# A change to a kernel

A Trainium2 kernel in Tile for eight cores. Each change is traced through the code before it is run; then its result is given, and at the end why.

## The inputs

From the reference program:

~~~python
kernel_name = 'mk_macaron_d1_jaxref_r8_d34b66'
~~~

The reference program's inputs, by name, type and shape, before any split over the cores:

~~~text
L0_attn_hidden_states: bfloat16 [1, 2048, 512]
L0_attn_Wq: bfloat16 [4096, 512]
L0_attn_Wk: bfloat16 [1024, 512]
L0_attn_Wv: bfloat16 [1024, 512]
L0_attn_Wo: bfloat16 [512, 4096]
L0_attn_Wg: bfloat16 [4096, 512]
L0_attn_Win: bfloat16 [32, 512]
L0_attn_dt_bias: bfloat16 [32]
L0_attn_A_log_bias: bfloat16 [32]
L0_attn_gnorm_w: bfloat16 [128]
L0_ffn_router_weight: bfloat16 [64, 512]
L0_ffn_router_bias: bfloat16 [64]
L0_ffn_expert_bias: bfloat16 [64, 512]
~~~

## The kernel

This version passes the check below.

~~~python
import numpy as np
import ml_dtypes
import concourse.bass as bass
import concourse.tile as tile
from concourse import mybir
BF = mybir.dt.bfloat16
F32 = mybir.dt.float32
ACT = mybir.ActivationFunctionType
ALU = mybir.AluOpType
PSUM = bass.MemoryType.PSUM
DRAM = bass.MemoryType.DRAM
GROUPS = [list(range(8))]
CORES = ("core_a", "core_b", "hbm")
P = 128
HID = 512
L = 2048
NCH = 16
NH = 4
def input_shard_spec():
    return {
        "L0_attn_Wq": (CORES, None),
        "L0_attn_Wk": (CORES, None),
        "L0_attn_Wv": (CORES, None),
        "L0_attn_Wg": (CORES, None),
        "L0_attn_Win": (CORES, None),
        "L0_attn_dt_bias": (CORES,),
        "L0_attn_A_log_bias": (CORES,),
        "L0_attn_Wo": (None, CORES),
    }
def _tables():
    inv = 1.0 / 10000.0 ** (np.arange(0, P, 2, dtype=np.float32) / P)
    ang = np.arange(L, dtype=np.float32)[None, :] * inv.astype(np.float32)[:, None]
    cos = np.concatenate([np.cos(ang), np.cos(ang)], 0)
    sin = np.concatenate([-np.sin(ang), np.sin(ang)], 0)
    idx = np.arange(P)
    b16 = lambda a: np.ascontiguousarray(a.astype(ml_dtypes.bfloat16))
    sel = np.zeros((P, 8, P), np.float32)
    for n in range(8):
        for s in range(8):
            for t in range(16):
                sel[s * 16 + t, n, n * 16 + t] = 1.0
    return dict(
        cs=b16(np.stack([cos, sin], 1)),
        ident=b16(np.eye(P)),
        ident32=np.eye(P, dtype=np.float32),
        ones=b16(np.full((P, P), 1.0 / P)),
        sel=b16(sel),
        tri=(idx[:, None] <= idx[None, :]).astype(np.float32),
        one32=np.ones((P, P), np.float32),
        mask=np.where(idx[None, :] >= idx[:, None], 0.0, -1e30).astype(np.float32),
    )
def kernel(tc: tile.TileContext, ins: dict, outs: list) -> None:
    from contextlib import ExitStack
    nc = tc.nc
    out = outs[0]
    x_d = ins["L0_attn_hidden_states"]
    with ExitStack() as es:
        const = es.enter_context(tc.tile_pool(name="const", bufs=1))
        big = es.enter_context(tc.tile_pool(name="big", bufs=1))
        work = es.enter_context(tc.tile_pool(name="work", bufs=2))
        small = es.enter_context(tc.tile_pool(name="small", bufs=4))
        psum = es.enter_context(tc.tile_pool(name="psum", bufs=1, space=PSUM))
        dram = es.enter_context(tc.tile_pool(name="dram", bufs=1, space=DRAM))
        def pst(tag, bufs, shape=(P, 512), dt=F32):
            return psum.tile(list(shape), dt, name="ps_" + tag, tag=tag, bufs=bufs)
        nc.scalar.preload_act_table_set("natural_log_exp_and_others")
        pid = nc.sync.partition_id()
        xv = x_d.rearrange("o (a n r t) h -> (o r) a n t h", a=2, n=8, r=8, t=16)
        xb = []
        for a in range(2):
            t = big.tile([P, HID], BF, name=f"xb{a}")
            nc.sync.dma_start(
                out=t[:],
                in_=xv[bass.ds(pid, 1), a].rearrange("o n t h -> (o n) t h"),
            )
            xb.append(t)
        tab = _tables()
        def load_const(name, dt):
            arr = tab[name]
            d = nc.inline_tensor(arr, name=f"c_{name}")
            t = const.tile(list(arr.shape), dt, name=name)
            nc.gpsimd.dma_start(out=t[:], in_=d[:])
            return t
        ident = load_const("ident", BF)
        rw = const.tile([64, HID], BF, name="rw")
        nc.sync.dma_start(out=rw[:], in_=ins["L0_ffn_router_weight"][:, :])
        eb = const.tile([64, HID], BF, name="eb")
        nc.sync.dma_start(out=eb[:], in_=ins["L0_ffn_expert_bias"][:, :])
        rb = const.tile([1, 64], BF, name="rb")
        nc.sync.dma_start(out=rb[:], in_=ins["L0_ffn_router_bias"][:].unsqueeze(0))
        onesrow = const.tile([1, P], BF, name="onesrow")
        nc.vector.memset(onesrow[:], 1.0)
        eps = const.tile([P, 1], F32, name="eps")
        nc.vector.memset(eps[:], 1e-5)
        def load_w(key, rows):
            nt = rows // P
            tag = {"Wq": "ktok", "Wg": "vtok", "Wo": "gate"}.get(key, "raw_" + key)
            t = big.tile([P, nt, HID], BF, name="raw_" + key, tag=tag, bufs=4 if tag == "gate" else 1)
            nc.sync.dma_start(
                out=t[:], in_=ins["L0_attn_" + key].rearrange("(a p) h -> p a h", p=P)
            )
            return t
        win = const.tile([NH, HID], BF, name="raw_Win")
        nc.sync.dma_start(out=win[:], in_=ins["L0_attn_Win"][:, :])
        wv = load_w("Wv", 128)
        wk = load_w("Wk", 128)
        wg = load_w("Wg", 512)
        wq = load_w("Wq", 512)
        wo = load_w("Wo", 512)
        dtb = const.tile([P, NH], BF, name="dtb")
        nc.sync.dma_start(out=dtb[:], in_=ins["L0_attn_dt_bias"][:].partition_broadcast(P))
        alog = const.tile([P, NH], BF, name="alog")
        nc.sync.dma_start(
            out=alog[:], in_=ins["L0_attn_A_log_bias"][:].partition_broadcast(P)
        )
        gw = const.tile([P, 1], BF, name="gw")
        nc.sync.dma_start(out=gw[:], in_=ins["L0_attn_gnorm_w"][:].unsqueeze(1))
        tri = load_const("tri", F32)
        one32 = load_const("one32", F32)
        ident32 = load_const("ident32", F32)
        mask = load_const("mask", F32)
        ones = load_const("ones", BF)
        cs_t = load_const("cs", BF)
        sel = load_const("sel", BF)
        rwT = const.tile([P, 4, 64], BF, name="rwT")
        pt = pst("proj", 2, (P, 4, 64), BF)
        for kt in range(4):
            nc.tensor.transpose(pt[:, kt, :], rw[:, kt * P : (kt + 1) * P], ident[:64, :64])
        nc.vector.tensor_copy(rwT[:], pt[:])
        def ln_stats(src, nm):
            st = small.tile([P, 6], F32, name="st", tag="st")
            nc.vector.bn_stats(st[:], src)
            mv = small.tile([P, 2], F32, name="mv", tag="mv")
            nc.vector.bn_aggr(mv[:], st[:])
            rs = small.tile([P, 1], F32, name="rs", tag="rs")
            nc.scalar.activation(rs[:], mv[:, 1:2], ACT.Ln, bias=eps[:])
            nc.scalar.activation(rs[:], rs[:], ACT.Exp, scale=-0.5)
            return mv, rs
        def normed_T(src, mv, rs, dst):
            h = work.tile([P, HID], BF, name="h", tag="h")
            nc.vector.tensor_scalar(
                h[:], src, mv[:, 0:1], rs[:], op0=ALU.subtract, op1=ALU.mult
            )
            p = pst("proj", 2, (P, 4, P), BF)
            for kt in range(4):
                nc.tensor.transpose(p[:, kt, :], h[:, kt * P : (kt + 1) * P], ident[:])
            nc.vector.tensor_copy(dst, p[:])
        def ffn(src, dst):
            for _ in ffn_steps(src, dst):
                pass
        def ffn_steps(src, dst):
            mv, rs = ln_stats(src, "f")
            yield
            hT = work.tile([P, 4, P], BF, name="hT", tag="hT")
            normed_T(src, mv, rs, hT[:])
            pl = pst("proj", 2, (P, 64))
            for kt in range(4):
                nc.tensor.matmul(pl[:], hT[:, kt, :], rwT[:, kt, :], start=kt == 0, stop=False)
            nc.tensor.matmul(pl[:], onesrow[:], rb[:], start=False, stop=True)
            m8 = small.tile([P, 8], F32, name="m8", tag="m8")
            nc.vector.max(m8[:], pl[:])
            nm = small.tile([P, 1], F32, name="nm", tag="nm")
            nc.vector.tensor_scalar(nm[:], m8[:, 0:1], -1.0, None, op0=ALU.mult)
            ex = small.tile([P, 64], F32, name="ex", tag="ex")
            z = small.tile([P, 1], F32, name="z", tag="z")
            nc.scalar.activation(ex[:], pl[:], ACT.Exp, bias=nm[:], accum_out=z[:])
            yield
            w = small.tile([P, 64], BF, name="w", tag="w")
            ws = small.tile([P, 1], F32, name="ws", tag="ws")
            nc.vector.scalar_tensor_tensor(
                w[:], pl[:], m8[:, 7:8], ex[:], op0=ALU.is_ge, op1=ALU.mult, accum_out=ws[:]
            )
            pw = pst("proj", 2, (64, P), BF)
            nc.tensor.transpose(pw[:], w[:], ident[:])
            wT = small.tile([64, P], BF, name="wT", tag="wT")
            nc.vector.tensor_copy(wT[:], pw[:])
            pm = pst("proj", 2)
            nc.tensor.matmul(pm[:], wT[:], eb[:], start=True, stop=True)
            s2 = small.tile([P, 1], F32, name="s2", tag="s2")
            nc.vector.tensor_scalar(z[:], z[:], 2.0, None, op0=ALU.mult)
            nc.vector.reciprocal(s2[:], z[:])
            u = small.tile([P, 1], F32, name="u", tag="u")
            nc.vector.scalar_tensor_tensor(
                u[:], ws[:], s2[:], rs[:], op0=ALU.mult, op1=ALU.mult
            )
            c = small.tile([P, 1], F32, name="c", tag="c")
            nc.vector.tensor_scalar(c[:], mv[:, 0:1], u[:], -1.0, op0=ALU.mult, op1=ALU.mult)
            nc.vector.tensor_scalar(u[:], u[:], 1.0, None, op0=ALU.add)
            t = work.tile([P, HID], F32, name="t", tag="fft", bufs=1)
            nc.vector.tensor_scalar(t[:], src, u[:], c[:], op0=ALU.mult, op1=ALU.add)
            nc.vector.scalar_tensor_tensor(
                dst, pm[:], s2[:], t[:], op0=ALU.mult, op1=ALU.add
            )
        def exchange(cc, k, dst, src, pattern, repeat):
            kw = dict(repeat=pattern) if repeat else dict(rearrange=pattern)
            inc = cc.remote_dma_broadcast_einops(dst, src, remote_sem=cc.sems[k], **kw)
            cc.wait_inc(cc.sems[k], inc, acquire=[dst])
        x1 = []
        every = []
        evs = [big.tile([P, 8, 4, P], BF, name=f"ev{a}", tag=f"ev{a}") for a in range(2)]
        cc1 = es.enter_context(ExitStack())
        ccg = cc1.enter_context(
            tc.collective(replica_groups=GROUPS, shared_outs=[e[:] for e in evs], sems=2)
        )
        for a in range(2):
            t = big.tile([P, HID], F32, name=f"x1_{a}")
            ffn(xb[a][:], t[:])
            x1.append(t)
            mv, rs = ln_stats(t[:], "n")
            hn = work.tile([P, 4, P], BF, name="hn", tag="hn")
            normed_T(t[:], mv, rs, hn[:])
            ev = evs[a]
            exchange(ccg, a, ev[:], hn[:], "R p k f -> S p R k f", True)
            hc = big.tile([P, 4, 8, P], BF, name=f"hc{a}")
            for kt in range(4):
                nc.vector.tensor_copy(
                    hc[:, kt].rearrange("p n (r t) -> p n r t", r=8),
                    ev[:, :, kt, :].rearrange("p r (n t) -> p n r t", n=8),
                )
            every.append(hc)
        cc1.close()
        recv = [big.tile([P, 8, HID], BF, name=f"recv{a}") for a in range(2)]
        fin = [big.tile([P, 8, HID], BF, name=f"fin{a}", tag=f"ev{a}") for a in range(2)]
        cc = es.enter_context(
            tc.collective(
                replica_groups=GROUPS,
                shared_outs=[t[:] for t in recv + fin],
                sems=10,
            )
        )
        def wT4(dst, srcs, scale=None):
            p = pst("proj", 2, (P, 4, P), BF)
            for i, s in enumerate(srcs):
                nc.tensor.transpose(p[:, i, :], s, ident[:])
            if scale is None:
                nc.scalar.copy(dst, p[:])
            else:
                nc.vector.tensor_scalar(dst, p[:], scale, None, op0=ALU.mult)
        sl = lambda i: slice(i * P, (i + 1) * P)
        wvT = const.tile([P, 4, 132], BF, name="wvT")
        wT4(wvT[:, :, 0:P], [wv[:, 0, sl(k)] for k in range(4)])
        pw_ = pst("proj", 2, (P, 4, NH), BF)
        for kt in range(4):
            nc.tensor.transpose(pw_[:, kt, :], win[:, sl(kt)], ident[:NH, :NH])
        nc.vector.tensor_copy(wvT[:, :, P : P + NH], pw_[:])
        wkT = const.tile([P, 4, P], BF, name="wkT")
        wT4(wkT[:], [wk[:, 0, sl(k)] for k in range(4)])
        wgT = const.tile([P, NH, 4, P], BF, name="wgT")
        wqT = const.tile([P, NH, 4, P], BF, name="wqT")
        woT = const.tile([P, NH, HID], BF, name="woT")
        for h in range(NH):
            wT4(wgT[:, h], [wg[:, h, sl(k)] for k in range(4)])
        for h in range(NH):
            wT4(wqT[:, h], [wq[:, h, sl(k)] for k in range(4)])
        gw32 = const.tile([P, 1], F32, name="gw32")
        nc.vector.tensor_copy(gw32[:], gw[:])
        for h in range(NH):
            wT4(
                woT[:, h, :].rearrange("p (a b) -> p a b", a=4),
                [wo[:, k, sl(h)] for k in range(4)],
                gw32[:],
            )
        nA = const.tile([P, NH], F32, name="nA")
        nc.scalar.activation(nA[:], alog[:], ACT.Exp)
        nc.vector.tensor_scalar(nA[:], nA[:], -1.0, None, op0=ALU.mult)
        gate, qT, qe, vw, dec = {}, {}, {}, {}, {}
        ktok = big.tile([P, NCH, P], BF, name="ktok", tag="ktok")
        vtok = big.tile([P, NCH, P], BF, name="vtok", tag="vtok")
        bcol = big.tile([P, NCH, NH], F32, name="bcol")
        cdec = big.tile([P, NCH, NH], F32, name="cdec")
        wcol = big.tile([P, NCH, NH], F32, name="wcol")
        def grp(g, kt):
            n0 = (g % 2) * 4
            return every[g // 2][:, kt, n0 : n0 + 4, :]
        def v_dt(half):
            ev = every[half]
            zt = small.tile([P, 8, NH], F32, name="zt", tag="zt", bufs=2)
            for n2 in range(4):
                p = pst("proj", 2, (P, 2, 256))
                for j in range(2):
                    n = n2 * 2 + j
                    for kt in range(4):
                        nc.tensor.matmul(
                            p[:, j, 0:132],
                            ev[:, kt, n, :],
                            wvT[:, kt, :],
                            start=kt == 0,
                            stop=kt == 3,
                        )
                c0 = half * 8 + n2 * 2
                nc.scalar.copy(vtok[:, c0 : c0 + 2, :], p[:, :, 0:P])
                nc.vector.tensor_tensor(
                    zt[:, n2 * 2 : n2 * 2 + 2, :],
                    p[:, :, P : P + NH],
                    dtb[:].unsqueeze(1).broadcast_to([P, 2, NH]),
                    op=ALU.add,
                )
            yield
            s32 = lambda nm: small.tile([P, 8, NH], F32, name=nm, tag=nm, bufs=2)
            na = s32("na")
            nc.vector.scalar_tensor_tensor(
                na[:], zt[:], -1.0, zt[:], op0=ALU.mult, op1=ALU.min
            )
            nc.scalar.activation(na[:], na[:], ACT.Exp)
            nc.scalar.activation(na[:], na[:], ACT.Ln, bias=1.0)
            dt = s32("dt")
            nc.vector.scalar_tensor_tensor(
                dt[:], zt[:], 0.0, na[:], op0=ALU.max, op1=ALU.add
            )
            g = s32("g")
            nc.vector.tensor_tensor(
                g[:], dt[:], nA[:].unsqueeze(1).broadcast_to([P, 8, NH]), op=ALU.mult
            )
            pg = pst("proj", 2, (P, 2, 32))
            gf = g[:].rearrange("p a b -> p (a b)")
            nc.tensor.matmul(pg[:, 0, :], tri[:], gf, start=True, stop=True)
            nc.tensor.matmul(pg[:, 1, :], one32[:], gf, start=True, stop=True)
            G = s32("G")
            Gf = G[:].rearrange("p a b -> p (a b)")
            nc.vector.tensor_copy(Gf, pg[:, 0, :])
            hs = slice(half * 8, half * 8 + 8)
            nc.scalar.activation(
                cdec[:, hs, :].rearrange("p a b -> p (a b)"), pg[:, 1, :], ACT.Exp
            )
            nc.vector.tensor_scalar(dt[:], dt[:], 1e-18, None, op0=ALU.max)
            nc.scalar.activation(dt[:], dt[:], ACT.Ln)
            nc.vector.tensor_tensor(bcol[:, hs, :], dt[:], G[:], op=ALU.subtract)
            wl = s32("wl")
            nc.vector.tensor_tensor(
                wl[:].rearrange("p a b -> p (a b)"),
                pg[:, 1, :],
                bcol[:, hs, :].rearrange("p a b -> p (a b)"),
                op=ALU.add,
            )
            nc.scalar.activation(wcol[:, hs, :], wl[:], ACT.Exp)
            pr = pst("proj", 2, (32, P))
            nc.tensor.transpose(pr[:], Gf, ident32[:])
            grow = small.tile([32, P], F32, name="grow", tag="grow", bufs=2)
            nc.vector.tensor_copy(grow[:], pr[:])
            erow = small.tile([32, P], BF, name="erow", tag="erow", bufs=2)
            nc.scalar.activation(erow[:], pr[:], ACT.Exp)
            gd = dram.tile([32, P], F32, name=f"gd{half}")
            ed = dram.tile([32, P], BF, name=f"ed{half}")
            nc.sync.dma_start(out=gd[:], in_=grow[:])
            nc.sync.dma_start(out=ed[:], in_=erow[:])
            gb[half] = (gd, ed)
        def bcast(c, gd, ed):
            rs = slice((c % 8) * 4, (c % 8) * 4 + 8)
            Gb = work.tile([P, 8 * P], F32, name="Gb", tag="Gb")
            eGb = work.tile([P, 8 * P], BF, name="eGb", tag="eGb")
            nc.sync.dma_start(
                out=Gb[:], in_=gd[rs, :].rearrange("a b -> (a b)").partition_broadcast(P)
            )
            nc.sync.dma_start(
                out=eGb[:], in_=ed[rs, :].rearrange("a b -> (a b)").partition_broadcast(P)
            )
            v = lambda t: t[:].rearrange("p (n h i) -> p n h i", n=2, h=NH)
            return v(Gb), v(eGb)
        def gates(g):
            gate[g] = big.tile([P, NH, 512], BF, name="gate", tag="gate", bufs=4)
            for h in range(NH):
                p = pst("proj", 2)
                for kt in range(4):
                    nc.tensor.matmul(
                        p[:], wgT[:, h, kt, :], grp(g, kt), start=kt == 0, stop=kt == 3
                    )
                nc.scalar.activation(
                    gate[g][:, h, :], p[:], ACT.Silu
                )
        def qk_steps(g):
            qT[g] = big.tile([P, NH + 1, 512], BF, name="qT", tag="qT", bufs=3)
            gs = slice(g * 512, (g + 1) * 512)
            for hs in ((0, 4), (1, 2), (3,)):
                nh = len(hs)
                raw = work.tile([P, 2, 512], BF, name="raw", tag="raw", bufs=3)
                sw = work.tile([P, 2, 512], BF, name="sw", tag="sw", bufs=3)
                for j, h in enumerate(hs):
                    p = pst("proj", 2)
                    for kt in range(4):
                        w = wkT[:, kt, :] if h == 4 else wqT[:, h, kt, :]
                        nc.tensor.matmul(p[:], w, grp(g, kt), start=kt == 0, stop=kt == 3)
                    nc.scalar.copy(raw[:, j, :], p[:])
                nc.sync.dma_start(out=sw[0:64, 0:nh], in_=raw[64:128, 0:nh])
                nc.sync.dma_start(out=sw[64:128, 0:nh], in_=raw[0:64, 0:nh])
                bc = lambda i: cs_t[:, i, gs].unsqueeze(1).broadcast_to([P, nh, 512])
                st = hs[1] - hs[0] if nh == 2 else 1
                dst = qT[g][:, hs[0] : hs[-1] + 1 : st, :]
                nc.vector.tensor_tensor(raw[:, 0:nh], raw[:, 0:nh], bc(0), op=ALU.mult)
                nc.vector.tensor_tensor(sw[:, 0:nh], sw[:, 0:nh], bc(1), op=ALU.mult)
                nc.vector.tensor_tensor(dst, raw[:, 0:nh], sw[:, 0:nh], op=ALU.add)
                if 4 in hs:
                    p = pst("proj", 2, (P, 4, P), BF)
                    for j in range(4):
                        nc.tensor.transpose(p[:, j, :], qT[g][:, NH, sl(j)], ident[:])
                    nc.vector.tensor_copy(ktok[:, g * 4 : g * 4 + 4, :], p[:])
                yield
        def decays(c, Gb, eGb):
            n = c % 2
            gm = work.tile([P, NH, P], F32, name="gm", tag="gm")
            nc.gpsimd.tensor_tensor(
                gm[:], Gb[:, n], mask[:].unsqueeze(1).broadcast_to([P, NH, P]), op=ALU.add
            )
            dec[c] = big.tile([P, NH, P], BF, name="dec", tag="dec", bufs=6)
            vw[c] = big.tile([P, NH, P], BF, name="vw", tag="vw", bufs=4)
            for h in range(NH):
                nc.scalar.activation(
                    dec[c][:, h, :], gm[:, h, :], ACT.Exp, bias=bcol[:, c, h : h + 1]
                )
            nc.gpsimd.tensor_tensor(
                vw[c][:],
                vtok[:, c, :].unsqueeze(1).broadcast_to([P, NH, P]),
                wcol[:, c, :].unsqueeze(2).broadcast_to([P, NH, P]),
                op=ALU.mult,
            )
        state = {}
        def scores(c):
            cs = sl(c % 4)
            qt = qT[c // 4]
            ps = pst("s", 1, (P, NH, P))
            nc.tensor.matmul(ps[:], qt[:, NH, cs], qt[:, 0:NH, cs], start=True, stop=True)
            sd = work.tile([P, NH, P], BF, name="sd", tag="sd")
            nc.vector.tensor_tensor(sd[:], ps[:], dec[c][:], op=ALU.mult)
            state["sd", c] = sd
            if c > 0:
                qe[c] = big.tile([P, NH, P], BF, name="qe", tag="qe", bufs=4)
                nc.vector.tensor_tensor(
                    qe[c][:],
                    qT[c // 4][:, 0:NH, sl(c % 4)],
                    bb[c // 2][1][:, c % 2],
                    op=ALU.mult,
                )
        def yout(c):
            cs = sl(c % 4)
            py = pst("y", 2, (P, NH, P))
            nc.tensor.matmul(
                py[:], vtok[:, c, :], state.pop(("sd", c))[:], start=True, stop=c == 0
            )
            if c > 0:
                sb = state["S"]
                for h in range(NH):
                    nc.tensor.matmul(
                        py[:, h, :], sb[:, h, :], qe[c][:, h, :], start=False, stop=h == NH - 1
                    )
            if c < NCH - 1:
                pc = pst("c", 1, (P, NH, P))
                nc.tensor.matmul(pc[:], ktok[:, c, :], vw[c][:], start=True, stop=True)
                sb = work.tile([P, NH, P], BF, name="sb", tag="sb")
                if c == 0:
                    nc.vector.tensor_copy(sb[:], pc[:])
                else:
                    for h in range(NH):
                        nc.vector.scalar_tensor_tensor(
                            sb[:, h, :],
                            state["S"][:, h, :],
                            cdec[:, c, h : h + 1],
                            pc[:, h, :],
                            op0=ALU.mult,
                            op1=ALU.add,
                        )
                state["S"] = sb
            sq = work.tile([P, NH, P], BF, name="sq", tag="sq")
            nc.scalar.activation(sq[:], py[:], ACT.Square)
            yg = work.tile([P, NH, P], BF, name="yg", tag="yg")
            nc.vector.tensor_tensor(yg[:], py[:], gate[c // 4][:, :, cs], op=ALU.mult)
            pss = pst("ss", 1, (P, NH, P))
            nc.tensor.matmul(pss[:], ones[:], sq[:], start=True, stop=True)
            state["y", c] = (yg, pss)
        def norm(c):
            yg, pss = state.pop(("y", c))
            lt = work.tile([P, NH, P], F32, name="lt", tag="lt", bufs=1)
            nc.scalar.activation(lt[:], pss[:], ACT.Ln, bias=eps[:])
            rr = work.tile([P, NH, P], BF, name="rr", tag="rr")
            nc.scalar.activation(rr[:], lt[:], ACT.Exp, scale=-0.5)
            nc.vector.tensor_tensor(yg[:], yg[:], rr[:], op=ALU.mult)
            state["yn", c] = yg
        def proj_out(c):
            yg = state.pop(("yn", c))
            po = pst("o", 1)
            for h in range(NH):
                nc.tensor.matmul(
                    po[:], yg[:, h, :], woT[:, h, :], start=h == 0, stop=h == NH - 1
                )
            if c % 2 == 0:
                state["o"] = work.tile([P, 2, HID], BF, name="ob", tag="ob")
            ob = state["o"]
            nc.scalar.copy(ob[:, c % 2, :], po[:])
            if c % 2 == 1:
                n = c % 8
                exchange(
                    cc,
                    c // 2,
                    recv[c // 8][:, n - 1 : n + 1, :],
                    ob[:],
                    "R (S t) c f -> S (R t) c f",
                    False,
                )
        ov = out.rearrange("o (a n r t) h -> (o a) n t r h", a=2, n=8, r=8, t=16)
        def finish_steps(a):
            pa = pst("proj", 2)
            for n in range(8):
                nc.tensor.matmul(pa[:], sel[:, n, :], recv[a][:, n, :], start=n == 0, stop=n == 7)
            x2 = work.tile([P, HID], F32, name="x2", tag="x2", bufs=1)
            nc.vector.tensor_tensor(x2[:], pa[:], x1[a][:], op=ALU.add)
            yield
            ob = work.tile([P, HID], BF, name="fo", tag="fo", bufs=1)
            yield from ffn_steps(x2[:], ob[:])
            exchange(cc, 8 + a, fin[a][:], ob[:], "R p f -> S p R f", True)
            for n in range(8):
                nc.sync.dma_start(out=ov[a, n], in_=fin[a][n * 16 : (n + 1) * 16])
            yield
        gb = [None, None]
        bb = {}
        def dec_step(c):
            if c >= NCH:
                return
            if c % 2 == 0:
                bb[c // 2] = bcast(c, *gb[c // 8])
            decays(c, *bb[c // 2])
        with tc.manual_schedule(engines={mybir.EngineType.Activation}):
            va = v_dt(0)
            next(va)
            list(va)
            gates(0)
            gates(1)
            list(qk_steps(0))
            vb = v_dt(1)
            next(vb)
            gates(2)
            gates(3)
            nc.scalar.preload_act_table_set("natural_log_exp_and_others")
            dec_step(0)
            dec_step(1)
            list(vb)
            fillers = []
            fa = None
            scores(0)
            for c in range(NCH):
                if c % 4 == 0 and c < 12:
                    fillers = qk_steps(c // 4 + 1)
                yout(c)
                dec_step(c + 2)
                if c + 1 < NCH:
                    if c % 4 == 3:
                        list(fillers)
                    else:
                        next(fillers, None)
                    scores(c + 1)
                norm(c)
                if c > 0:
                    proj_out(c - 1)
                if c == 10:
                    fa = finish_steps(0)
                if c >= 10:
                    next(fa, None)
            list(fa)
            proj_out(NCH - 1)
        list(finish_steps(1))
~~~

## The check

Each version is built for the chip and then run in the instruction-level simulator with its race detector on. The run must end, and the outputs must be finite and agree with the reference within bounds. A version can fail by a data race, a semaphore race, a deadlock, NaN or inf, wrong values, a read of memory that it has not written, or a refusal by the build. The simulator fills memory that was never written with NaN and refuses most reads of bytes that still belong to an earlier tile. Tile gives a tile its slot at its first write; tiles of one tag take their slots in the order in which the code first writes them, while other ready work may be reordered; a deadlock over slots is found when the kernel is built.

## Change 1, to the kernel above

~~~diff
--- before.py
+++ after.py
@@ -211,23 +211,15 @@
             normed_T(t[:], mv, rs, hn[:])
             ev = evs[a]
             exchange(ccg, a, ev[:], hn[:], "R p k f -> S p R k f", True)
-            hc = big.tile([P, 4, 8, P], BF, name=f"hc{a}")
+            every.append(big.tile([P, 4, 8, P], BF, name=f"hc{a}"))
+        cc1.close()
+        def hcopy(a):
             for kt in range(4):
                 nc.vector.tensor_copy(
-                    hc[:, kt].rearrange("p n (r t) -> p n r t", r=8),
-                    ev[:, :, kt, :].rearrange("p r (n t) -> p n r t", n=8),
+                    every[a][:, kt].rearrange("p n (r t) -> p n r t", r=8),
+                    evs[a][:, :, kt, :].rearrange("p r (n t) -> p n r t", n=8),
                 )
-            every.append(hc)
-        cc1.close()
         recv = [big.tile([P, 8, HID], BF, name=f"recv{a}") for a in range(2)]
-        fin = [big.tile([P, 8, HID], BF, name=f"fin{a}", tag=f"ev{a}") for a in range(2)]
-        cc = es.enter_context(
-            tc.collective(
-                replica_groups=GROUPS,
-                shared_outs=[t[:] for t in recv + fin],
-                sems=10,
-            )
-        )
         def wT4(dst, srcs, scale=None):
             p = pst("proj", 2, (P, 4, P), BF)
             for i, s in enumerate(srcs):
@@ -367,70 +359,91 @@
                 nc.scalar.activation(
                     gate[g][:, h, :], p[:], ACT.Silu
                 )
-        def qk_steps(g):
-            qT[g] = big.tile([P, NH + 1, 512], BF, name="qT", tag="qT", bufs=3)
+        def qk_unit(g, h):
+            if g not in qT:
+                qT[g] = big.tile([P, NH + 1, 512], BF, name="qT", tag="qT", bufs=3)
+            raw = work.tile([P, 512], BF, name="raw", tag="raw", bufs=4)
+            sw = work.tile([P, 512], BF, name="sw", tag="sw", bufs=4)
+            p = pst("proj", 2)
+            for kt in range(4):
+                w = wkT[:, kt, :] if h == 4 else wqT[:, h, kt, :]
+                nc.tensor.matmul(p[:], w, grp(g, kt), start=kt == 0, stop=kt == 3)
+            nc.scalar.copy(raw[:], p[:])
+            nc.sync.dma_start(out=sw[0:64], in_=raw[64:128])
+            nc.sync.dma_start(out=sw[64:128], in_=raw[0:64])
+            return g, h, raw, sw
+        def rope(unit):
+            g, h, raw, sw = unit
             gs = slice(g * 512, (g + 1) * 512)
-            for hs in ((0, 4), (1, 2), (3,)):
-                nh = len(hs)
-                raw = work.tile([P, 2, 512], BF, name="raw", tag="raw", bufs=3)
-                sw = work.tile([P, 2, 512], BF, name="sw", tag="sw", bufs=3)
-                for j, h in enumerate(hs):
-                    p = pst("proj", 2)
-                    for kt in range(4):
-                        w = wkT[:, kt, :] if h == 4 else wqT[:, h, kt, :]
-                        nc.tensor.matmul(p[:], w, grp(g, kt), start=kt == 0, stop=kt == 3)
-                    nc.scalar.copy(raw[:, j, :], p[:])
-                nc.sync.dma_start(out=sw[0:64, 0:nh], in_=raw[64:128, 0:nh])
-                nc.sync.dma_start(out=sw[64:128, 0:nh], in_=raw[0:64, 0:nh])
-                bc = lambda i: cs_t[:, i, gs].unsqueeze(1).broadcast_to([P, nh, 512])
-                st = hs[1] - hs[0] if nh == 2 else 1
-                dst = qT[g][:, hs[0] : hs[-1] + 1 : st, :]
-                nc.vector.tensor_tensor(raw[:, 0:nh], raw[:, 0:nh], bc(0), op=ALU.mult)
-                nc.vector.tensor_tensor(sw[:, 0:nh], sw[:, 0:nh], bc(1), op=ALU.mult)
-                nc.vector.tensor_tensor(dst, raw[:, 0:nh], sw[:, 0:nh], op=ALU.add)
-                if 4 in hs:
-                    p = pst("proj", 2, (P, 4, P), BF)
-                    for j in range(4):
-                        nc.tensor.transpose(p[:, j, :], qT[g][:, NH, sl(j)], ident[:])
-                    nc.vector.tensor_copy(ktok[:, g * 4 : g * 4 + 4, :], p[:])
-                yield
-        def decays(c, Gb, eGb):
-            n = c % 2
+            nc.vector.tensor_tensor(raw[:], raw[:], cs_t[:, 0, gs], op=ALU.mult)
+            nc.vector.tensor_tensor(sw[:], sw[:], cs_t[:, 1, gs], op=ALU.mult)
+            nc.vector.tensor_tensor(qT[g][:, h, :], raw[:], sw[:], op=ALU.add)
+        def k_transpose(g):
+            p = pst("proj", 2, (P, 4, P), BF)
+            for j in range(4):
+                nc.tensor.transpose(p[:, j, :], qT[g][:, NH, sl(j)], ident[:])
+            nc.vector.tensor_copy(ktok[:, g * 4 : g * 4 + 4, :], p[:])
+        bb = {}
+        gms = {}
+        gb = [None, None]
+        def p_gm(c):
+            if c >= NCH:
+                return
+            if c % 2 == 0:
+                bb[c // 2] = bcast(c, *gb[c // 8])
             gm = work.tile([P, NH, P], F32, name="gm", tag="gm")
             nc.gpsimd.tensor_tensor(
-                gm[:], Gb[:, n], mask[:].unsqueeze(1).broadcast_to([P, NH, P]), op=ALU.add
-            )
+                gm[:],
+                bb[c // 2][0][:, c % 2],
+                mask[:].unsqueeze(1).broadcast_to([P, NH, P]),
+                op=ALU.add,
+            )
+            gms[c] = gm
+        def a_dec(c):
+            if c >= NCH:
+                return
+            gm = gms.pop(c)
             dec[c] = big.tile([P, NH, P], BF, name="dec", tag="dec", bufs=6)
-            vw[c] = big.tile([P, NH, P], BF, name="vw", tag="vw", bufs=4)
             for h in range(NH):
                 nc.scalar.activation(
                     dec[c][:, h, :], gm[:, h, :], ACT.Exp, bias=bcol[:, c, h : h + 1]
                 )
+        def p_vw(c):
+            if c >= NCH - 1:
+                return
+            vw[c] = big.tile([P, NH, P], BF, name="vw", tag="vw", bufs=4)
             nc.gpsimd.tensor_tensor(
                 vw[c][:],
                 vtok[:, c, :].unsqueeze(1).broadcast_to([P, NH, P]),
                 wcol[:, c, :].unsqueeze(2).broadcast_to([P, NH, P]),
                 op=ALU.mult,
             )
+        def p_qe(c):
+            if c >= NCH or c == 0:
+                return
+            qe[c] = big.tile([P, NH, P], BF, name="qe", tag="qe", bufs=4)
+            nc.gpsimd.tensor_tensor(
+                qe[c][:],
+                qT[c // 4][:, 0:NH, sl(c % 4)],
+                bb[c // 2][1][:, c % 2],
+                op=ALU.mult,
+            )
         state = {}
-        def scores(c):
+        def t_scores(c):
+            if c >= NCH:
+                return
             cs = sl(c % 4)
             qt = qT[c // 4]
             ps = pst("s", 1, (P, NH, P))
             nc.tensor.matmul(ps[:], qt[:, NH, cs], qt[:, 0:NH, cs], start=True, stop=True)
+            state["s", c] = ps
+        def v_sd(c):
+            if c >= NCH:
+                return
             sd = work.tile([P, NH, P], BF, name="sd", tag="sd")
-            nc.vector.tensor_tensor(sd[:], ps[:], dec[c][:], op=ALU.mult)
+            nc.vector.tensor_tensor(sd[:], state.pop(("s", c))[:], dec[c][:], op=ALU.mult)
             state["sd", c] = sd
-            if c > 0:
-                qe[c] = big.tile([P, NH, P], BF, name="qe", tag="qe", bufs=4)
-                nc.vector.tensor_tensor(
-                    qe[c][:],
-                    qT[c // 4][:, 0:NH, sl(c % 4)],
-                    bb[c // 2][1][:, c % 2],
-                    op=ALU.mult,
-                )
-        def yout(c):
-            cs = sl(c % 4)
+        def t_y(c):
             py = pst("y", 2, (P, NH, P))
             nc.tensor.matmul(
                 py[:], vtok[:, c, :], state.pop(("sd", c))[:], start=True, stop=c == 0
@@ -441,59 +454,86 @@
                     nc.tensor.matmul(
                         py[:, h, :], sb[:, h, :], qe[c][:, h, :], start=False, stop=h == NH - 1
                     )
-            if c < NCH - 1:
-                pc = pst("c", 1, (P, NH, P))
-                nc.tensor.matmul(pc[:], ktok[:, c, :], vw[c][:], start=True, stop=True)
-                sb = work.tile([P, NH, P], BF, name="sb", tag="sb")
-                if c == 0:
-                    nc.vector.tensor_copy(sb[:], pc[:])
-                else:
-                    for h in range(NH):
-                        nc.vector.scalar_tensor_tensor(
-                            sb[:, h, :],
-                            state["S"][:, h, :],
-                            cdec[:, c, h : h + 1],
-                            pc[:, h, :],
-                            op0=ALU.mult,
-                            op1=ALU.add,
-                        )
-                state["S"] = sb
+            state["py", c] = py
+        def t_cs(c):
+            if c >= NCH - 1:
+                return
+            pc = pst("c", 1, (P, NH, P))
+            nc.tensor.matmul(pc[:], ktok[:, c, :], vw[c][:], start=True, stop=True)
+            state["pc"] = pc
+        def v_S(c):
+            if c >= NCH - 1:
+                return
+            pc = state.pop("pc")
+            sb = work.tile([P, NH, P], BF, name="sb", tag="sb")
+            if c == 0:
+                nc.vector.tensor_copy(sb[:], pc[:])
+            else:
+                for h in range(NH):
+                    nc.vector.scalar_tensor_tensor(
+                        sb[:, h, :],
+                        state["S"][:, h, :],
+                        cdec[:, c, h : h + 1],
+                        pc[:, h, :],
+                        op0=ALU.mult,
+                        op1=ALU.add,
+                    )
+            state["S"] = sb
+        def a_sq(c):
             sq = work.tile([P, NH, P], BF, name="sq", tag="sq")
-            nc.scalar.activation(sq[:], py[:], ACT.Square)
+            nc.scalar.activation(sq[:], state["py", c][:], ACT.Square)
+            state["sq", c] = sq
+        def v_yg(c):
             yg = work.tile([P, NH, P], BF, name="yg", tag="yg")
-            nc.vector.tensor_tensor(yg[:], py[:], gate[c // 4][:, :, cs], op=ALU.mult)
+            nc.vector.tensor_tensor(
+                yg[:], state.pop(("py", c))[:], gate[c // 4][:, :, sl(c % 4)], op=ALU.mult
+            )
+            state["yg", c] = yg
+        def t_ss(c):
             pss = pst("ss", 1, (P, NH, P))
-            nc.tensor.matmul(pss[:], ones[:], sq[:], start=True, stop=True)
-            state["y", c] = (yg, pss)
-        def norm(c):
-            yg, pss = state.pop(("y", c))
+            nc.tensor.matmul(
+                pss[:], ones[:], state.pop(("sq", c))[:], start=True, stop=True
+            )
+            state["ss", c] = pss
+        def a_rr(c):
             lt = work.tile([P, NH, P], F32, name="lt", tag="lt", bufs=1)
-            nc.scalar.activation(lt[:], pss[:], ACT.Ln, bias=eps[:])
+            nc.scalar.activation(lt[:], state.pop(("ss", c))[:], ACT.Ln, bias=eps[:])
             rr = work.tile([P, NH, P], BF, name="rr", tag="rr")
             nc.scalar.activation(rr[:], lt[:], ACT.Exp, scale=-0.5)
-            nc.vector.tensor_tensor(yg[:], yg[:], rr[:], op=ALU.mult)
-            state["yn", c] = yg
-        def proj_out(c):
-            yg = state.pop(("yn", c))
+            state["rr", c] = rr
+        def v_yn(c):
+            if c < 0:
+                return
+            yg = state["yg", c]
+            nc.vector.tensor_tensor(yg[:], yg[:], state.pop(("rr", c))[:], op=ALU.mult)
+        def t_o(c):
+            if c < 0:
+                return
+            yg = state.pop(("yg", c))
             po = pst("o", 1)
             for h in range(NH):
                 nc.tensor.matmul(
                     po[:], yg[:, h, :], woT[:, h, :], start=h == 0, stop=h == NH - 1
                 )
+            state["po", c] = po
+        def a_ob(c):
+            if c < 0:
+                return
             if c % 2 == 0:
                 state["o"] = work.tile([P, 2, HID], BF, name="ob", tag="ob")
-            ob = state["o"]
-            nc.scalar.copy(ob[:, c % 2, :], po[:])
-            if c % 2 == 1:
-                n = c % 8
-                exchange(
-                    cc,
-                    c // 2,
-                    recv[c // 8][:, n - 1 : n + 1, :],
-                    ob[:],
-                    "R (S t) c f -> S (R t) c f",
-                    False,
-                )
+            nc.scalar.copy(state["o"][:, c % 2, :], state.pop(("po", c))[:])
+        def send(c):
+            if c < 0 or c % 2 == 0:
+                return
+            n = c % 8
+            exchange(
+                cc,
+                c // 2,
+                recv[c // 8][:, n - 1 : n + 1, :],
+                state["o"][:],
+                "R (S t) c f -> S (R t) c f",
+                False,
+            )
         ov = out.rearrange("o (a n r t) h -> (o a) n t r h", a=2, n=8, r=8, t=16)
         def finish_steps(a):
             pa = pst("proj", 2)
@@ -508,50 +548,93 @@
             for n in range(8):
                 nc.sync.dma_start(out=ov[a, n], in_=fin[a][n * 16 : (n + 1) * 16])
             yield
-        gb = [None, None]
-        bb = {}
-        def dec_step(c):
-            if c >= NCH:
-                return
-            if c % 2 == 0:
-                bb[c // 2] = bcast(c, *gb[c // 8])
-            decays(c, *bb[c // 2])
-        with tc.manual_schedule(engines={mybir.EngineType.Activation}):
+        ET = mybir.EngineType
+        with tc.manual_schedule(
+            engines={ET.Activation, ET.PE, ET.DVE, ET.Pool}
+        ):
+            hcopy(0)
             va = v_dt(0)
             next(va)
             list(va)
+            p_gm(0)
+            pend = [qk_unit(0, 4), qk_unit(0, 0)]
+            p_gm(1)
+            p_vw(0)
+            p_vw(1)
+            for h in (1, 2, 3):
+                u = qk_unit(0, h)
+                rope(pend.pop(0))
+                pend.append(u)
             gates(0)
+            for u in pend:
+                rope(u)
+            pend = []
             gates(1)
-            list(qk_steps(0))
+            k_transpose(0)
+            hcopy(1)
+            fin = [
+                big.tile([P, 8, HID], BF, name=f"fin{a}", tag=f"ev{a}") for a in range(2)
+            ]
+            cc = es.enter_context(
+                tc.collective(
+                    replica_groups=GROUPS,
+                    shared_outs=[t[:] for t in recv + fin],
+                    sems=10,
+                )
+            )
             vb = v_dt(1)
             next(vb)
             gates(2)
             gates(3)
             nc.scalar.preload_act_table_set("natural_log_exp_and_others")
-            dec_step(0)
-            dec_step(1)
+            p_qe(1)
+            a_dec(0)
+            t_scores(0)
+            v_sd(0)
+            p_gm(2)
+            a_dec(1)
             list(vb)
-            fillers = []
+            units = [(g, h) for g in (1, 2, 3) for h in (4, 0, 1, 2, 3)]
+            pace = {0: 2, 1: 2, 2: 1, 3: 1, 4: 1, 5: 1, 6: 2, 7: 1, 8: 1, 9: 1, 10: 2}
             fa = None
-            scores(0)
+            done_k = []
             for c in range(NCH):
-                if c % 4 == 0 and c < 12:
-                    fillers = qk_steps(c // 4 + 1)
-                yout(c)
-                dec_step(c + 2)
-                if c + 1 < NCH:
-                    if c % 4 == 3:
-                        list(fillers)
-                    else:
-                        next(fillers, None)
-                    scores(c + 1)
-                norm(c)
-                if c > 0:
-                    proj_out(c - 1)
-                if c == 10:
+                t_y(c)
+                t_scores(c + 1)
+                t_cs(c)
+                a_sq(c)
+                a_ob(c - 2)
+                a_dec(c + 2)
+                v_yn(c - 1)
+                v_sd(c + 1)
+                v_S(c)
+                v_yg(c)
+                for u in pend:
+                    rope(u)
+                    if u[1] == 4:
+                        done_k.append(u[0])
+                pend = []
+                for _ in range(pace.get(c, 0)):
+                    pend.append(qk_unit(*units.pop(0)))
+                if done_k and c % 4 == 2:
+                    k_transpose(done_k.pop(0))
+                t_ss(c)
+                a_rr(c)
+                t_o(c - 1)
+                p_qe(c + 1 if c else 0)
+                p_qe(2) if c == 0 else None
+                p_vw(c + 2)
+                p_gm(c + 3)
+                send(c - 2)
+                if c == 11:
                     fa = finish_steps(0)
-                if c >= 10:
+                if c >= 11:
                     next(fa, None)
+            c = NCH
+            a_ob(c - 2)
+            v_yn(c - 1)
+            t_o(c - 1)
+            a_ob(c - 1)
+            send(c - 1)
             list(fa)
-            proj_out(NCH - 1)
         list(finish_steps(1))
~~~

### Trace

1. Hunks in order.
   - Hunk 1: the `hc` copies become `hcopy(a)`, called later. `cc1.close()` now precedes the reads of `evs`, and `fin`/`cc` move down.
   - Hunk 2: `qk_steps` becomes `qk_unit`/`rope`/`k_transpose`; `raw`/`sw` become [P,512] with 4 bufs (tag `proj`, `qT` with 3 bufs). `decays` splits into `p_gm`, `a_dec`, `p_vw`, and `qe` moves to the Pool engine. `scores` splits into `t_scores` and `v_sd`.
   - Hunk 3: `yout`, `norm` and `proj_out` split into per-engine pieces (PSUM tags y, c, ss, o; work tags sq, yg, rr, ob).
   - Hunk 4: the schedule becomes manual on four engines, with `pace`, `units` and `pend`.

2. Do `hcopy` and `fin` keep their order? `hcopy(0)` precedes `v_dt(0)`, which reads `every[0]`. `gates(0)`, `gates(1)` and group 0 use `g // 2 = 0`. `hcopy(1)` is written before `fin` takes tags ev0/ev1, and before `v_dt(1)`. The exchange's `acquire=[dst]` covers the arrival of the data. How a collective behaves when opened inside the manual block is not printed; no verdict rests on it.

3. Group 0 of the rotary work. `pend=[(0,4),(0,0)]`. The loop issues (0,1), rope(0,4); (0,2), rope(0,0); (0,3), rope(0,1). Units (0,2) and (0,3) are roped after `gates(0)`. At most three `raw`/`sw` pairs are live, against four slots. `k_transpose(0)` and `t_scores(0)` both follow every rope of group 0, so qT[0] is complete. Closed.

4. `gm` has two slots. gm(0) and gm(1) fill them; `a_dec(0)` precedes `p_gm(2)`, so slot 0 is free. At c=0 `p_gm(3)` needs gm(1), read by the earlier `a_dec(1)`. At c=1 `p_gm(4)` needs gm(2), read by `a_dec(2)` at c=0. The `Gb`/`eGb` pair for c=4 replaces bb[0], whose last reader is `p_qe(1)`, already issued. No cycle here.

5. Are the new Pool operands legal? `qe` reads qT and eGb and writes `big`, all SBUF and bf16. The Trainium skill's PSUM page bars the Pool engine only from PSUM. The duplicate `p_qe(2)` (c=0, and again at c=1 through `c + 1`) only writes a second tile; `t_y(2)` reads the later one. `p_qe(3)` comes at c=2, before `t_y(3)`. Legal and ordered.

6. PSUM and output pieces. The tags total proj 2, s 1, y 2, c 1, ss 1, o 1, which is 8 banks. With one `s` bank, `t_scores(c+1)` follows `v_sd(c)` from the preceding trip. `a_ob(c-2)` comes before `t_o(c-1)`, freeing the one `o` bank. `yg` has two slots; yg(c) replaces yg(c-2), last read by `t_o(c-2)` at trip c-1. At the tail, `a_ob(14)`, `v_yn(15)`, `t_o(15)`, `a_ob(15)`, `send(15)` is consistent. No cycle.

7. Loop pacing for group 1. `units` begins (1,4),(1,0),(1,1),(1,2),(1,3), and `pace` gives 2, 2, 1 for c = 0, 1, 2.
   - c=0: projects (1,4) and (1,0) into `pend`.
   - c=1: ropes those two, then projects (1,1) and (1,2).
   - c=2: ropes (1,1) and (1,2), runs `k_transpose(1)` (`done_k=[1]`, c%4==2), then projects (1,3).
   - c=3: `t_y(3)`, then `t_scores(4)`, and only later `for u in pend: rope(u)`, which is rope(1,3).

   Is qT[1] complete when `t_scores(4)` reads it?

8. `t_scores(4)` sets `qt = qT[4 // 4]`, that is qT[1], and `cs = sl(0)`. Its matmul moves `qt[:, 0:NH, cs]`, heads 0 to 3, columns 0:128. Head 3's only writer is `nc.vector.tensor_tensor(qT[g][:, h, :], raw[:], sw[:], op=ALU.add)` with g=1, h=3, which rope(1,3) issues later in the same trip. Dependencies follow the access history in written order, so rope(1,3) is at most held behind the matmul's read; nothing makes the matmul wait for it. The old code ran each projection and its rope in one step and called `list(fillers)` at `c % 4 == 3` before `scores(c + 1)`; both are gone.

9. What do those bytes hold? The `qT` tag has three slots: group 0 takes the first and group 1 a second, first written by rope(1,4) at c=1. No earlier tile of the tag used that slot, and nothing else writes qT[1][:,3,:]. The simulator therefore has them as never written, filled with NaN. The fault sits in program order, so it is present on every schedule.

10. Later groups.
   - Group 2: c=3 to c=5 project (2,4), (2,0), (2,1), and c=6 projects (2,2) and (2,3), roped at c=7 after `t_scores(8)`. Heads 2 and 3 of the third slot are unwritten at that read.
   - Group 3: (3,2) and (3,3) are projected at c=10 and roped at c=11 after `t_scores(12)`. That slot was group 0's, so the bytes belong to an earlier tile.

   `pace` sums to 15, so no unit is lost; the units are one trip late. `p_qe(4)` at the end of c=3 does follow rope(1,3), so `qe` is unaffected.

11. Is there an earlier failure? `finish_steps(0)` starts at c=11, after `send(7)` at c=9, so recv[0] is filled. `k_transpose` at c = 2, 6, 10 follows the K rope of its group (c = 1, 4, 8) and precedes `t_cs` of chunks 4, 8, 12. SBUF does not grow: `raw` plus `sw` go from 12 KiB to 8 KiB per partition. No slot cycle appeared in steps 3 to 6.

12. Weighing. One certain fault recurs three times, first at `t_scores(4)` in trip c=3: the PE reads head 3 of qT[1] before any instruction writes it. The read of unwritten memory ranks first. The forecast is a failure by that read.

Verdict before the run: it reads memory that it has not written, or goes out of bounds (chance of passing: 3 in 100).

### Result

The version read memory that it had not written, or went out of bounds.

~~~text
concourse.bass_interp.WorkerFailure: Worker process crashed during simulation: 2 (exit code 1), 3 (exit code 1), 4 (exit code 1), 5 (exit code 1), 6 (exit code 1), 7 (exit code 1), 8 (exit code 1)
Worker 2 raised RuntimeError: Attempt to read data for sbuf tensor qT_809 (id: 144) accessed memory that's partially uninitialized
(The other workers' errors are in this exception's `raised`, and on stderr.)
~~~

## Trying a fix

Steps 7 to 10 found this fault. The message's `qT_809` is a `qT` tile, partially uninitialized at a read, as step 8 describes for `t_scores(4)`; worker 2 is the one quoted. A repair must rope every pending unit before `t_scores(c + 1)`; moving the block there covers all three groups.

~~~diff
--- before.py
+++ after.py
@@ -601,4 +601,9 @@
             for c in range(NCH):
                 t_y(c)
+                for u in pend:
+                    rope(u)
+                    if u[1] == 4:
+                        done_k.append(u[0])
+                pend = []
                 t_scores(c + 1)
                 t_cs(c)
@@ -610,9 +615,4 @@
                 v_S(c)
                 v_yg(c)
-                for u in pend:
-                    rope(u)
-                    if u[1] == 4:
-                        done_k.append(u[0])
-                pend = []
                 for _ in range(pace.get(c, 0)):
                     pend.append(qk_unit(*units.pop(0)))
~~~

The last units of groups 1, 2 and 3 are projected at c=2, 6 and 10, so their ropes now precede `t_scores(4)`, `t_scores(8)` and `t_scores(12)`. Their inputs come from the preceding trip, so the earlier Vector position closes no cycle; tile counts and space stay the same. `k_transpose` keeps its trips. What remains is a fault hidden behind the first, most likely at the collective opened inside the manual block or in the output tail. Chance of passing: 83 in 100.

The patched version passed the check.

The pass confirms the cure: the ropes due before `t_scores(4)`, `t_scores(8)` and `t_scores(12)` now precede them. It was not run on a chip. "must rope every pending unit" is too wide: only trips 3, 7 and 11 need it. On the other trips the move gives up the ropes' place behind `v_yg(c)` in the manual Vector order. An earlier `pace` is another place to mend.

## Why change 1 failed

The rule comes from the check and the code: a read needs an earlier write, and dependencies follow the order in which the code writes the accesses. Before the change, `next(fillers, None)` at `c % 4` of 0, 1 and 2 ran all three steps of `qk_steps`, each with its projection and its rope, ahead of `scores(c + 1)` at `c % 4 == 3`; `list(fillers)` there had nothing left to issue.

A chip would be harmed (not run): the matmul would take stale bytes for head 3 and the scores would be wrong.

The trace in hindsight. The forecast of the failure was right. Steps 7 and 8 decided it, by following (1,3) from `pend` to its rope against `t_scores(4)`. Step 7 has one order wrong: at c=2 the code projects (1,3) first and writes `k_transpose(1)` after it; nothing turns on this, since rope(1,4) comes at c=1.

Step 10 says "the units are one trip late", which is too wide: only (1,3), (2,2), (2,3), (3,2) and (3,3) miss their deadline in the failing version; the other ten are roped in time. The patched version leaves `pace` alone and ropes those five ahead of the scores in the same trip, so the later faults at `t_scores(8)` and `t_scores(12)` are gone as well.

Step 2 left the collective opened inside the manual block open; the patched version keeps it there and passes, so the check accepts it. Step 5 found the duplicate `p_qe(2)` harmless to ordering, and the patched version passes with it in place.

To carry over. When a drain before a consumer is replaced by a pace table, compute for each unit the trip of its last write and compare its place within that trip with the consumer's, up to the last unit of every group.
